# A change to a kernel

A Trainium2 kernel in raw Bass. Each change is traced through the code before it is run; then its result is given, and at the end why.

## The inputs

From the reference program:

~~~python
kernel_name = 'mk_gnn_ffn_d1_gnn_r8_95a2b8'
~~~

The reference program's inputs, by name, type and shape:

~~~text
x: float32 [12500, 256]
src: int32 [200000]
dst: int32 [200000]
edge_weight: float32 [200000]
L0_gnn_eps: float32 [1]
L0_gnn_W1: float32 [256, 256]
L0_gnn_b1: float32 [256]
L0_gnn_g1: float32 [256]
L0_gnn_be1: float32 [256]
L0_gnn_W2: float32 [256, 256]
L0_gnn_b2: float32 [256]
L0_gnn_g2: float32 [256]
L0_gnn_be2: float32 [256]
L0_ffn_W1: float32 [256, 1024]
L0_ffn_b1: float32 [1024]
L0_ffn_Wg: float32 [1024, 8]
L0_ffn_bg: float32 [8]
L0_ffn_Wd: float32 [8, 1024, 256]
L0_ffn_bd: float32 [8, 256]
~~~

## The kernel

This version passes the check below. Parts that the changes do not touch are left out, as marked.

~~~python
from contextlib import ExitStack
import concourse.bass as bass
from concourse import mybir
F32 = mybir.dt.float32
BF16 = mybir.dt.bfloat16
I32 = mybir.dt.int32
ALU = mybir.AluOpType
ACT = mybir.ActivationFunctionType
AX = mybir.AxisListType
P = 128
N = 12500
E = 200000
D = 256
DH = D // P
HID = 1024
KC = HID // P
NE = 8
EPS = 1e-5
CH = 4
CN = CH * P
NCH = -(-N // CN)
NPAD = NCH * CN
LAST = NCH - 1
# ... lines 24 to 32 left out
EGROUPS = ECOLS // G
PAIRS = -(-ETILES // (2 * G))
GROUPS = 2 * PAIRS
FULL_BLOCKS = E // (P * P)
REST = E - FULL_BLOCKS * P * P
REST_ROWS = REST // P
REST_LAST = REST % P
BN_COLS = 500
BN_N = N // BN_COLS
CAP = -(-(N + 2 * (P - 1)) // 8) * 8
PAIRS_E = NE // 2
NOWHERE = PAIRS_E * CAP
# ... lines 45 to 55 stand in the diff
    def __init__(self, eng, sem):
        self.eng, self.sem, self.n = eng, sem, 0
    def restart(self):
        self.eng.sem_clear(self.sem)
        self.n = 0
    def link(self, ins):
        self.n += 1
        ins.then_inc(self.sem, 1)
        self.eng.wait_ge(self.sem, self.n)
class Memory:
    def __init__(self, nc, ctx, phase):
        self.nc, self.ctx, self.phase = nc, ctx, phase
    def sb(self, name, shape, dt=F32):
        return self.ctx.enter_context(self.nc.sbuf_tensor(f"{self.phase}_{name}", shape, dt))
    def ps(self, name, shape, dt=F32):
        return self.ctx.enter_context(self.nc.psum_tensor(f"{self.phase}_{name}", shape, dt))
    def sem(self, name):
        return self.ctx.enter_context(self.nc.semaphore(f"{self.phase}_{name}"))
def prepare(nc, c, x, src, dst, weight, gnn_eps, table, accs, halves, edge_cols, bases, flag):
    with ExitStack() as ctx:
        m = Memory(nc, ctx, "prep")
        xt = m.sb("xt", [P, 2, CH, D])
        xn = m.sb("xn", [P, 2, CH, D])
        own = m.sb("own", [P, 2, CH, D])
        stats = m.sb("stats", [P, CH, 6])
        mv = m.sb("mv", [P, 2, CH, 2])
        var = m.sb("var", [P, CH, 1])
        std = m.sb("std", [P, 2, CH, 1])
        rstd = m.sb("rstd", [P, CH, 1])
# ... lines 85 to 101 left out
        rev = m.sb("rev", [P, NE], I32)
        turned = m.ps("turned", [P, 2048])
        turned2 = m.ps("turned2", [P, 2048])
        x_in = [m.sem(f"x_in{s}") for s in range(2)]
# ... lines 106 to 110 left out
        consts = m.sem("consts")
        iotas = m.sem("iotas")
        var_ready = m.sem("var_ready")
        std_ready = m.sem("std_ready")
        xn_ready = m.sem("xn_ready")
# ... lines 116 to 126 left out
        steps_sem = m.sem("steps")
        def chunk(t, i):
            return t[ds(i * CN, CN), :].rearrange("(j p) f -> p j f", p=P)
        def blocks(a):
            return a[0:FULL_BLOCKS * P * P].rearrange("(b q e) -> q b e", q=P, e=P)
        with nc.Block() as block:
            @block.sync
            def _(sp):
# ... lines 135 to 143 left out
                def load(i, s):
                    sp.dma_start(xt[:, s, :, :], chunk(x, i)).then_inc(x_in[s], 16)
                load(0, 0)
                load(1, 1)
                with sp.Fori(1, LAST // 2, 1) as i:
                    for s in range(2):
                        sp.wait_ge(xn_ready, 2 * i + s - 1)
                        load(2 * i + s, s)
                sp.wait_ge(slot_set, 1)
                full = (N - LAST * CN) // P
                part = (N - LAST * CN) % P
                sp.dma_start(xt[:, 0, 0:full, :],
                             x[LAST * CN:LAST * CN + full * P, :].rearrange("(j p) f -> p j f", p=P)).then_inc(x_in[0], 16)
                sp.dma_start(xt[0:part, 0, full, :], x[N - part:N, :]).then_inc(x_in[0], 16)
                sp.wait_ge(zero_set, 1)
                for t in accs[1:]:
                    sp.dma_start(t.rearrange("(p r) f -> p (r f)", p=P).rearrange("p (z w) -> p z w", z=ZRUNS),
                                 zeros[:].unsqueeze(1).to_broadcast([P, ZRUNS, ROWS * D // P // ZRUNS])).then_inc(zero_out, 16)
                for t in (table, accs[0]):
                    sp.dma_start(t[NPAD:ROWS, :], zeros[:, 0:D]).then_inc(zero_out, 16)
                sp.wait_ge(half_ready, 2)
                for h, half in enumerate((nhi, nlo)):
                    sp.dma_start(halves[h:h + 1, :].rearrange("o (b q e) -> (o q) b e", q=P, e=P),
                                 half[:, :, :]).then_inc(half_out, 16)
# ... lines 168 to 170 left out
            def _(pool):
# ... lines 172 to 178 left out
                pool.iota(rev[:], [[-1, NE]], base=NE, channel_multiplier=0).then_inc(iotas, 1)
            @block.scalar
            def _(act):
                act.wait_ge(consts, 1)
                def turn(i, s, before):
                    act.wait_ge(var_ready, i + 1)
                    act.activation(std[:, s], var[:], ACT.Sqrt).then_inc(std_ready, 1)
                    act.wait_ge(xn_ready, i + 1)
                    act.dma_start(chunk(table, i), xn[:, s]).then_inc(xn_out[s], 16)
                    if not isinstance(i, int) or i >= 2:
                        act.wait_ge(own_out[s], 16 * before)
                    act.activation(own[:, s], xn[:, s], ACT.Identity, scale=eps1[:, 0:1]).then_inc(own_ready, 1)
                    act.wait_ge(own_ready, i + 1)
                    act.dma_start(chunk(accs[0], i), own[:, s]).then_inc(own_out[s], 16)
# ... lines 193 to 198 left out
                for s in range(2):
                    act.wait_ge(xn_out[s], 16 * (LAST // 2 + 1 - s))
                    act.wait_ge(own_out[s], 16 * (LAST // 2 + 1 - s))
            @block.vector
            def _(dve):
# ... lines 204 to 215 left out
                dve.tensor_scalar(eps1[:], eps_in[:], 1.0, None, ALU.add).then_inc(consts, 1)
                dve.memset(c.joins[0:2, :], 1.0).then_inc(steps_sem, 1)
                dve.wait_ge(steps_sem, 1)
                dve.memset(c.joins[0:1, :], float(P)).then_inc(steps_sem, 1)
# ... lines 220 to 224 left out
                dve.sem_inc(half_ready, 1)
                steps.link(dve.tensor_scalar(nhalf[:], nsrc[:], P - 1, None, ALU.bitwise_and))
                steps.link(dve.tensor_copy(nlo[:], nhalf[:]))
                dve.sem_inc(half_ready, 1)
                dve.tensor_copy(nf[:], nsrc[:]).then_inc(flat_ready, 1)
                dve.tensor_copy(ng[:], ndst[:]).then_inc(flat_ready, 1)
                def turn(i, s, before):
                    steps.restart()
                    dve.wait_ge(x_in[s], 16 * (before + 1) if not isinstance(i, int) or i < LAST else 16 * (before + 2))
# ... lines 234 to 239 left out
                    dve.tensor_scalar(var[:], mv[:, s, :, 1:2], EPS, None, ALU.add).then_inc(var_ready, 1)
                    dve.wait_ge(std_ready, i + 1)
# ... lines 242 to 267 left out
                first = turned2[:, 0:EGROUPS]
# ... lines 269 to 287 left out
            def _(pe):
                def turn(to, a):
# ... lines 290 to 303 left out
def add_edges(nc, c, table, accs, halves, edge_cols, bases, flag):
    with ExitStack() as ctx:
# ... lines 306 to 334 left out
        pool_turn = m.sem("pool_turn")
        act_turn = m.sem("act_turn")
        sp_turn = m.sem("sp_turn")
        steps_sem = m.sem("steps")
        QUADS = G // 2
        PER = G // STREAMS
        def later(i, by):
            return not isinstance(i, int) or i >= by
# ... lines 343 to 348 left out
        with nc.Block() as block:
            @block.sync
            def _(sp):
# ... lines 352 to 372 left out
            def _(pool):
                general = pool.value_load(flag[0:1, 0:1], min_val=0, max_val=1)
                def gather(i, s):
# ... lines 376 to 379 left out
                    for t in range(G):
                        pool.indirect_dma_start(
                            out=gathered[:, s, t, :], out_offset=None, in_=table[:, :],
                            in_offset=bass.IndirectOffsetOnAxis(ap=node[:, s, t:t + 1], axis=0),
                        ).then_inc(gather_in, 16)
                def group(i, s, fast):
                    if not fast:
                        gather(i, s)
                    for t in range(G):
# ... lines 389 to 395 left out
                        pool.indirect_dma_start(
                            out=accs[t % STREAMS][:, :],
                            out_offset=bass.IndirectOffsetOnAxis(ap=target[:, s, t:t + 1], axis=0),
# ... lines 399 to 407 left out
            def _(dve):
# ... lines 409 to 445 left out
            def _(pe):
# ... lines 447 to 499 left out
            def _(act):
# ... lines 501 to 526 left out
        self.ident = m.sb("ident", [P, P])
        self.before = m.sb("before", [P, P])
        self.after = m.sb("after", [P, P], BF16)
# ... lines 530 to 532 left out
        self.rev = m.sb("rev", [P, NE])
        self.ones = m.sb("ones", [P, P])
        self.ones16 = m.sb("ones16", [P, P], BF16)
        self.joins = m.sb("joins", [2, P], BF16)
def linear(nc, c, accs, w1, b1, g1, be1, w2, b2, g2, be2, hid, scale, shift):
    with ExitStack() as ctx:
# ... lines 539 to 541 left out
        w_sb = m.sb("w_sb", [P, 2, DH, D])
        vec = m.sb("vec", [P, 2, 3, DH])
        stats = m.sb("stats", [P, DH, BN_N, 6])
        mv = m.sb("mv", [P, DH, 2])
        std = m.sb("std", [P, DH])
# ... lines 547 to 549 left out
        ps_t = m.ps("ps_t", [P, 2, DH, CN])
        ps_h = m.ps("ps_h", [P, 2, DH, CN])
        params_in = m.sem("params_in")
# ... lines 553 to 559 left out
        var_ready = m.sem("var_ready")
        std_ready = m.sem("std_ready")
        norm_ready = m.sem("norm_ready")
        act_turn = m.sem("act_turn")
        dve_turn = m.sem("dve_turn")
        sp_turn = m.sem("sp_turn")
        steps_sem = m.sem("steps")
        def columns(i):
            return hid[:, :, ds(i * CN, CN)]
        def all_chunks(eng, chunk):
            chunk(0, 0, 0)
            chunk(1, 1, 0)
            with eng.Fori(1, LAST // 2, 1) as i:
                chunk(2 * i, 0, i)
                chunk(2 * i + 1, 1, i)
            chunk(LAST, 0, LAST // 2)
        def second(i):
            return not isinstance(i, int) or i >= 2
        with nc.Block() as block:
            @block.sync
            def _(sp):
                for a, (w, vs) in enumerate(((w1, (b1, g1, be1)), (w2, (b2, g2, be2)))):
                    sp.dma_start(w_sb[:, a, :, :], w.rearrange("(k p) o -> p k o", p=P)).then_inc(params_in, 16)
                    for b, v in enumerate(vs):
                        for h in range(DH):
                            sp.dma_start(vec[:, a, b, h:h + 1], v[h * P:(h + 1) * P].rearrange("(p o) -> p o", o=1)).then_inc(params_in, 16)
                def chunk(i, s, before):
                    if second(i):
                        sp.wait_ge(turned, i - 1)
                        sp.sem_inc(sp_turn, 1)
                    for k in range(STREAMS):
                        sp.dma_start(parts[:, s, k, :, :],
                                     accs[k][ds(i * CN, CN), :].rearrange("(j p) f -> p j f", p=P)).then_inc(parts_in[s], 16)
                all_chunks(sp, chunk)
            @block.gpsimd
            def _(pool):
                def chunk(i, s, before):
                    pool.wait_ge(parts_in[s], 16 * STREAMS * (before + 1))
                    pool.tensor_tensor(parts[:, s, 2], parts[:, s, 2], parts[:, s, 3], ALU.add).then_inc(half_sum, 1)
                all_chunks(pool, chunk)
            @block.vector
            def _(dve):
                steps = Steps(dve, steps_sem)
                def records(i, base):
                    dve.wait_ge(hid_ready, DH * (base + i + 1))
                    dve.sem_inc(dve_turn, 1)
# ... lines 606 to 608 left out
                def chunk1(i, s, before):
                    steps.restart()
                    dve.wait_ge(parts_in[s], 16 * STREAMS * (before + 1))
# ... lines 612 to 617 left out
                def affine(a, sc, sh, base):
# ... lines 619 to 623 left out
                    dve.tensor_scalar(tmp[:], mv[:, :, 1], EPS, None, ALU.add).then_inc(var_ready, 1)
                    dve.wait_ge(std_ready, a + 1)
# ... lines 626 to 629 left out
                    dve.sem_inc(norm_ready, 1)
                dve.wait_ge(params_in, 16 * 2 * (1 + 3 * DH))
                all_chunks(dve, chunk1)
                affine(0, sc1, sh1, 0)
                dve.wait_ge(hid_ready, DH * NCH)
# ... lines 635 to 638 left out
            def _(pe):
                pe.wait_ge(params_in, 16 * 2 * (1 + 3 * DH))
                def turn(i, s):
# ... lines 642 to 673 left out
            def _(act):
                act.wait_ge(params_in, 16 * 2 * (1 + 3 * DH))
                def keep_turned(i, s):
# ... lines 677 to 679 left out
                    act.activation(hT[:, s], ps_t[:, s], ACT.Copy).then_inc(hT_ready, 1)
                def keep_hidden(i, s, a, base):
                    for o in range(DH):
                        act.wait_ge(hid_done, DH * (base + i) + o + 1)
                        act.sem_inc(act_turn, 1)
                        act.activation(hid[:, o, ds(i * CN, CN)], ps_h[:, s, o, :], ACT.Identity,
                                       bias=vec[:, a, 0, o:o + 1]).then_inc(hid_ready, 1)
                def norm(i, s):
                    act.wait_ge(hid_done, DH * (NCH + i - 1))
                    act.sem_inc(act_turn, 1)
                    for k in range(DH):
                        ins = act.activation(hT[:, s, k, :], hid[:, k, ds(i * CN, CN)], ACT.Relu,
                                             scale=sc1[:, k:k + 1], bias=sh1[:, k:k + 1])
                    ins.then_inc(hT_ready, 1)
# ... lines 694 to 704 left out
                act.wait_ge(var_ready, 1)
                act.activation(std[:], tmp[:], ACT.Sqrt).then_inc(std_ready, 1)
                act.wait_ge(norm_ready, 1)
                norm(0, 1)
                with act.Fori(0, LAST // 2, 1) as i:
                    norm(2 * i + 1, 0)
                    keep_hidden(2 * i, 1, 1, NCH)
                    norm(2 * i + 2, 1)
                    keep_hidden(2 * i + 1, 0, 1, NCH)
                keep_hidden(LAST, 1, 1, NCH)
                act.wait_ge(var_ready, 2)
                act.activation(std[:], tmp[:], ACT.Sqrt).then_inc(std_ready, 1)
def gate(nc, c, x, w1, b1, wg, bg, hid, scale, shift, regions, ends):
    with ExitStack() as ctx:
        m = Memory(nc, ctx, "gate")
        w_sb = m.sb("w_sb", [P, DH, HID])
        wg_sb = m.sb("wg_sb", [P, KC, NE])
        b_sb = m.sb("b_sb", [P, KC])
# ... lines 723 to 741 stand in the diff
        token = m.sb("token", [P, CH])
        token_i = m.sb("token_i", [P, CH], I32)
        real = m.sb("real", [P, CH])
        stray = m.sb("stray", [P, CH])
        first = m.sb("first", [P, NE])
        first_i = m.sb("first_i", [P, NE], I32)
        sign_i = m.sb("sign_i", [P, NE], I32)
# ... lines 749 to 768 stand in the diff
        h_done = m.sem("h_done")
        h_ready = m.sem("h_ready")
# ... lines 771 to 926 stand in the diff
                    for j in range(CH):
# ... lines 928 to 976 stand in the diff
        b_sb = m.sb("b_sb", [P, NE, D])
        none = m.sb("none", [P, PAY])
        tile_i = m.sb("tile_i", [P, TTILES], I32)
        tile_f = m.sb("tile_f", [P, TTILES])
        past = m.sb("past", [P, TTILES])
        row = m.sb("row", [P, TTILES])
        expert = m.sb("expert", [P, TTILES])
        row_i = m.sb("row_i", [P, TTILES], I32)
        expert_i = m.sb("expert_i", [P, TTILES], I32)
        first = m.sb("first", [P, NE], I32)
        ntiles = m.sb("ntiles", [P, NE], I32)
        ntiles_f = m.sb("ntiles_f", [P, NE])
        cum = m.sb("cum", [P, NE])
# ... lines 990 to 996 stand in the diff
        ps_t = m.ps("ps_t", [P, 2, KC, P])
        ps_y = m.ps("ps_y", [P, 2, 512])
        w_in = m.sem("w_in")
        iotas = m.sem("iotas")
# ... lines 1001 to 1009 stand in the diff
        pool_turn = m.sem("pool_turn")
# ... lines 1011 to 1018 stand in the diff
                tile(u, u, 0)
            with eng.Fori(1, FULL, 1) as i:
                for u in range(U):
                    tile(U * i + u, u, i)
            for u in range(TTILES - U * FULL):
                tile(U * FULL + u, u, FULL)
        def later(i, by):
            return not isinstance(i, int) or i >= by
        with nc.Block() as block:
            @block.sync
            def _(sp):
                sp.wait_ge(none_set, 1)
                for e in range(NE):
                    end = sp.value_load(ends[0:1, e:e + 1], min_val=0, max_val=NOWHERE - P)
                    sp.dma_start(regions[ds(end, P), :], none[:]).then_inc(none_out, 16)
                sp.dma_start(regions[NOWHERE:NOWHERE + P, :], none[:]).then_inc(none_out, 16)
                sp.dma_start(b_sb[:].rearrange("p e f -> p (e f)"), bd.rearrange("e f -> (e f)").partition_broadcast(P)).then_inc(w_in, 16)
                for e in range(NE):
                    sp.dma_start(w_sb[:, e, :, :], wd[e].rearrange("(k p) o -> p k o", p=P)).then_inc(w_in, 16)
# ... lines 1038 to 1048 stand in the diff
                pool.iota(tile_i[:], [[1, TTILES]], base=0, channel_multiplier=0).then_inc(iotas, 1)
                pool.iota(first[:], [[CAP, PAIRS_E], [CAP - P, 2]], base=0, channel_multiplier=0).then_inc(iotas, 1)
                pool.iota(sign_i[:], [[0, PAIRS_E], [-2, 2]], base=1, channel_multiplier=0).then_inc(iotas, 1)
                def tile(i, u, turn):
                    pool.wait_ge(res_ready, i + 1)
                    pool.sem_inc(pool_turn, 1)
                    pool.indirect_dma_start(
                        out=out[:, :], out_offset=bass.IndirectOffsetOnAxis(ap=token[:, u % 2, :], axis=0),
                        in_=res[:, u % 2, :], in_offset=None, bounds_check=N - 1, oob_is_err=False,
                    ).then_inc(out_done[u % 2], 16)
                all_tiles(pool, tile)
                pool.wait_ge(out_done[0], 16 * ((TTILES + 1) // 2))
                pool.wait_ge(out_done[1], 16 * (TTILES // 2))
            @block.scalar
            def _(act):
                def tile(i, u, turn):
                    s = u % 2
                    act.wait_ge(turned, i + 1)
# ... lines 1067 to 1072 stand in the diff
                steps = Steps(dve, steps_sem)
                steps.link(dve.memset(none[:], 0.0))
                dve.memset(none[:, PAY_TOKEN:PAY_TOKEN + 1], float(NO_TOKEN)).then_inc(none_set, 1)
                dve.wait_ge(iotas, 3)
                steps.link(dve.tensor_copy(sign[:], sign_i[:]))
                steps.link(dve.tensor_copy(tile_f[:], tile_i[:]))
                steps.link(dve.tensor_tensor(cum[:], ends[:], first[:], ALU.subtract))
                steps.link(dve.tensor_tensor(cum[:], cum[:], sign[:], ALU.mult))
                steps.link(dve.tensor_scalar(cum[:], cum[:], float(P - 1), None, ALU.add))
                steps.link(dve.tensor_copy(ntiles[:], cum[:]))
                steps.link(dve.tensor_scalar(ntiles[:], ntiles[:], 7, None, ALU.arith_shift_right))
# ... lines 1084 to 1099 left out
                steps.link(dve.tensor_copy(row_i[:], row[:]))
                steps.link(dve.tensor_scalar(expert_i[:], expert[:], float(NE - 1), None, ALU.min))
                dve.sem_inc(table_ready, 1)
                dve.wait_ge(w_in, 16 * (NE + 1))
                dve.sem_inc(dve_turn, 1)
                def tile(i, u, turn):
                    s = u % 2
                    steps.restart()
                    e = dve.value_load(expert_i[0:1, ds(i, 1)], min_val=0, max_val=NE - 1)
                    dve.wait_ge(y_done, i + 1)
                    if later(i, 2):
# ... lines 1111 to 1119 stand in the diff
                pe.wait_ge(table_ready, 1)
# ... lines 1121 to 1131 stand in the diff
                    pe.wait_ge(hT_ready, i + 1)
                    if later(i, 2):
                        pe.wait_ge(res_ready, i - 1)
                    for k in range(KC):
                        ins = pe.matmul(ps_y[:, s, 0:D], hT[:, s, k, :], w_sb[:, ds(e, 1), k, :].rearrange("p o f -> p (o f)"),
                                        start=(k == 0), stop=(k == KC - 1))
                    ins.then_inc(y_done, 1)
                turn_tile(0, 0, 0)
                for u in range(1, U):
                    turn_tile(u, u, 0)
# ... lines 1142 to 1150 left out
def gnn_ffn(nc, x, src, dst, edge_weight, gnn_eps, gnn_w1, gnn_b1, gnn_g1, gnn_be1, gnn_w2, gnn_b2, gnn_g2, gnn_be2,
# ... lines 1152 to 1155 left out
    regions = nc.dram_tensor("regions", [REGION_ROWS, PAY], F32).ap()
# ... lines 1157 to 1190 left out
~~~

## The check

Each version is built for the chip and then run in the instruction-level simulator with its race detector on. The run must end, and the outputs must be finite and agree with the reference within bounds. A version can fail by a data race, a semaphore race, a deadlock, NaN or inf, wrong values, a read of memory that it has not written, or a refusal by the build. The simulator fills memory that was never written with NaN and refuses most reads of bytes that still belong to an earlier tile. The race detector takes semaphore waits and drains, with what follows from them, as order. Queue order serves between TensorE's matmuls and transposes, except in the row-tile case below; on another engine it does not order a compute instruction's write after an earlier compute instruction's read, whatever the distance. It also counts as data races, when nothing orders them, two engines on one PSUM bank and 32-partition quadrant, reads included; two matmuls from different row tiles of one tiling mode into one bank and quadrant; and two Pool instructions in which different Q7 cores both read or both write the same 16 partitions, the cores being counted from each operand's start partition. A wait on an engine's compute instruction covers its earlier compute instructions. Most reads of SBUF or PSUM bytes last written under another tensor's name are refused, padding included.

## Change 1, to the kernel above

~~~diff
--- before.py
+++ after.py
@@ -45,11 +45,14 @@
 STRAY = NOWHERE + P
 REGION_ROWS = STRAY + CN
 PAY_X = HID
-PAY_PROB = HID + D
-PAY_TOKEN = PAY_PROB + 1
-PAY = PAY_PROB + 4
+PAY_GATE = HID + D
+PAY_TOKEN = PAY_GATE + NE
+PAY = PAY_TOKEN + 4
 NO_TOKEN = 1 << 20
 TTILES = N // P + NE
+COUNT_AT = 2
+PLACE_AT = 3
+XN_AT = 6
 def ds(start, size):
     return bass.ds(start, size)
 class Steps:
@@ -723,19 +726,16 @@
         bg_sb = m.sb("bg_sb", [P, NE])
         out2 = m.sb("out2", [P, DH, CN])
         xt = m.sb("xt", [P, CH, D])
+        x2 = m.sb("x2", [P, 2, CH, D])
         xn = m.sb("xn", [P, CH, D])
-        xnT = m.sb("xnT", [P, DH, CN])
+        xnT = m.sb("xnT", [P, 2, DH, CN])
         act_h = m.sb("act_h", [P, KC, CN])
-        pay = m.sb("pay", [P, CH, PAY])
+        pay = m.sb("pay", [P, 2, CH, PAY])
         stats = m.sb("stats", [P, CH, 6])
         mv = m.sb("mv", [P, CH, 2])
-        var = m.sb("var", [P, CH, 1])
-        std = m.sb("std", [P, CH, 1])
         rstd = m.sb("rstd", [P, CH, 1])
         logit = m.sb("logit", [P, CH, NE])
         best = m.sb("best", [P, CH])
-        expd = m.sb("expd", [P, CH, NE])
-        total = m.sb("total", [P, CH])
         key = m.sb("key", [P, CH, NE])
         chosen = m.sb("chosen", [P, CH, NE])
         chosen16 = m.sb("chosen16", [P, CH, NE], BF16)
@@ -749,20 +749,21 @@
         sign = m.sb("sign", [P, NE])
         place = m.sb("place", [P, CH, NE])
         where = m.sb("where", [P, CH])
-        where_i = m.sb("where_i", [P, CH], I32)
+        where_i = m.sb("where_i", [P, 2, CH], I32)
         ps_x = m.ps("ps_x", [P, CH, D])
         ps_h = m.ps("ps_h", [P, 2, CN])
         ps_b = m.ps("ps_b", [P, 2, CH, P])
-        ps_g = m.ps("ps_g", [P, CH, NE])
-        ps_p = m.ps("ps_p", [P, CH + 1, NE])
+        ps_g = m.ps("ps_g", [P, 512])
+        ps_p = m.ps("ps_p", [P, 512])
+        ps_gate = ps_g[:, 0:CH * NE].rearrange("p (j e) -> p j e", e=NE)
+        ps_place = ps_p[:, 0:(CH + 1) * NE].rearrange("p (j e) -> p j e", e=NE)
         params_in = m.sem("params_in")
         iotas = m.sem("iotas")
-        consts = m.sem("consts")
         x_in = m.sem("x_in")
         out2_ready = m.sem("out2_ready")
         turned_back = m.sem("turned_back")
-        var_ready = m.sem("var_ready")
-        std_ready = m.sem("std_ready")
+        moments_ready = m.sem("moments_ready")
+        rstd_ready = m.sem("rstd_ready")
         xn_ready = m.sem("xn_ready")
         xn_turned = m.sem("xn_turned")
         xnT_ready = m.sem("xnT_ready")
@@ -771,156 +772,197 @@
         back_done = m.sem("back_done")
         back_ready = m.sem("back_ready")
         logit_done = m.sem("logit_done")
-        logit_ready = m.sem("logit_ready")
-        exp_ready = m.sem("exp_ready")
         chosen_ready = m.sem("chosen_ready")
         place_done = m.sem("place_done")
-        pay_ready = m.sem("pay_ready")
-        sent = m.sem("sent")
+        where_ready = m.sem("where_ready")
+        x2_copied = m.sem("x2_copied")
+        sent = [m.sem(f"sent{s}") for s in range(2)]
         act_turn = m.sem("act_turn")
         pool_turn = m.sem("pool_turn")
         steps_sem = m.sem("steps")
         PARAMS = 3 + KC
         def all_chunks(eng, chunk):
-            chunk(0)
-            with eng.Fori(1, LAST, 1) as i:
-                chunk(i)
-            chunk(LAST)
-        def later(i):
-            return not isinstance(i, int) or i >= 1
+            chunk(0, 0, 0)
+            chunk(1, 1, 0)
+            with eng.Fori(1, LAST // 2, 1) as i:
+                chunk(2 * i, 0, i)
+                chunk(2 * i + 1, 1, i)
+            chunk(LAST, 0, LAST // 2)
+        def later(i, by=1):
+            return not isinstance(i, int) or i >= by
+        def is_last(i):
+            return isinstance(i, int) and i == LAST
         with nc.Block() as block:
             @block.sync
             def _(sp):
+                def load(i):
+                    if later(i):
+                        sp.wait_ge(moments_ready, i)
+                    sp.dma_start(xt[:, 0, :], x[ds(i * CN, P), :]).then_inc(x_in, 16)
+                    if is_last(i):
+                        part = N - LAST * CN - P
+                        sp.dma_start(xt[0:part, 1, :], x[N - part:N, :]).then_inc(x_in, 16)
+                    else:
+                        sp.dma_start(xt[:, 1:CH, :], x[ds(i * CN + P, CN - P), :].rearrange("(j p) f -> p j f", p=P)).then_inc(x_in, 16)
+                load(0)
                 sp.dma_start(w_sb[:], w1.rearrange("(k p) o -> p k o", p=P)).then_inc(params_in, 16)
                 sp.dma_start(wg_sb[:], wg.rearrange("(k p) o -> p k o", p=P)).then_inc(params_in, 16)
                 sp.dma_start(bg_sb[:], bg.partition_broadcast(P)).then_inc(params_in, 16)
                 for k in range(KC):
                     sp.dma_start(b_sb[:, k:k + 1], b1[k * P:(k + 1) * P].rearrange("(p o) -> p o", o=1)).then_inc(params_in, 16)
-                def chunk(i):
-                    if later(i):
-                        sp.wait_ge(var_ready, i)
-                    if isinstance(i, int) and i == LAST:
-                        full, part = divmod(N - LAST * CN, P)
-                        sp.dma_start(xt[:, 0:full, :],
-                                     x[LAST * CN:LAST * CN + full * P, :].rearrange("(j p) f -> p j f", p=P)).then_inc(x_in, 16)
-                        sp.dma_start(xt[0:part, full, :], x[N - part:N, :]).then_inc(x_in, 16)
-                    else:
-                        sp.dma_start(xt[:], x[ds(i * CN, CN), :].rearrange("(j p) f -> p j f", p=P)).then_inc(x_in, 16)
-                all_chunks(sp, chunk)
+                load(1)
+                with sp.Fori(2, LAST, 1) as i:
+                    load(i)
+                load(LAST)
             @block.gpsimd
             def _(pool):
                 pool.iota(token_i[:], [[P, CH]], base=0, channel_multiplier=1).then_inc(iotas, 1)
                 pool.iota(first_i[:], [[CAP, PAIRS_E], [CAP - 1, 2]], base=0, channel_multiplier=0).then_inc(iotas, 1)
                 pool.iota(sign_i[:], [[0, PAIRS_E], [-2, 2]], base=1, channel_multiplier=0).then_inc(iotas, 1)
-                def chunk(i):
-                    pool.wait_ge(pay_ready, i + 1)
-                    pool.wait_ge(back_ready, KC * (i + 1))
+                def norm(i):
+                    pool.wait_ge(moments_ready, i + 1)
+                    if later(i):
+                        pool.wait_ge(xn_ready, i)
+                    pool.sem_inc(pool_turn, 1)
+                    pool.tensor_scalar(rstd[:], mv[:, :, 1:2], EPS, -0.5, ALU.add, ALU.pow).then_inc(rstd_ready, 1)
+                def send(i, s, before):
+                    pool.wait_ge(where_ready, i + 1)
                     pool.sem_inc(pool_turn, 1)
                     for j in range(CH):
                         pool.indirect_dma_start(
                             out=regions[:, :],
-                            out_offset=bass.IndirectOffsetOnAxis(ap=where_i[:, j:j + 1], axis=0),
-                            in_=pay[:, j, :], in_offset=None,
-                        ).then_inc(sent, 16)
+                            out_offset=bass.IndirectOffsetOnAxis(ap=where_i[:, s, j:j + 1], axis=0),
+                            in_=pay[:, s, j, :], in_offset=None,
+                        ).then_inc(sent[s], 16)
+                def chunk(i, s, before):
+                    if not is_last(i):
+                        norm(i + 1)
+                    if later(i):
+                        send(i - 1, 1 - s, None)
+                    if later(i, 2):
+                        pool.wait_ge(sent[s], 16 * CH * before)
+                        pool.sem_inc(pool_turn, 1)
+                    pool.tensor_copy(pay[:, s, :, PAY_X:PAY_X + D], x2[:, s]).then_inc(x2_copied, 1)
+                norm(0)
                 all_chunks(pool, chunk)
-                pool.wait_ge(sent, 16 * CH * NCH)
+                send(LAST, 0, None)
+                for s in range(2):
+                    pool.wait_ge(sent[s], 16 * CH * (LAST // 2 + 1 - s))
             @block.scalar
             def _(act):
                 act.wait_ge(params_in, 16 * PARAMS)
-                act.wait_ge(consts, 1)
-                def chunk(i):
+                def second_output(i):
                     if later(i):
                         act.wait_ge(turned_back, i)
-                    act.sem_inc(act_turn, 1)
+                        act.sem_inc(act_turn, 1)
                     for k in range(DH):
                         ins = act.activation(out2[:, k, :], hid[:, k, ds(i * CN, CN)], ACT.Relu,
                                              scale=scale[:, k:k + 1], bias=shift[:, k:k + 1])
                     ins.then_inc(out2_ready, 1)
-                    act.wait_ge(var_ready, i + 1)
-                    act.activation(std[:], var[:], ACT.Sqrt).then_inc(std_ready, 1)
+                def keep_xnT(i, s):
                     act.wait_ge(xn_turned, i + 1)
-                    act.activation(xnT[:], ps_x[:].rearrange("p c f -> p (c f)").rearrange("p (k n) -> p k n", k=DH), ACT.Copy).then_inc(xnT_ready, 1)
+                    act.activation(xnT[:, s], ps_x[:].rearrange("p c f -> p (c f)").rearrange("p (k n) -> p k n", k=DH),
+                                   ACT.Copy).then_inc(xnT_ready, 1)
+                def chunk(i, s, before):
+                    if not is_last(i):
+                        second_output(i + 1)
                     for k in range(KC):
                         act.wait_ge(h_done, KC * i + k + 1)
-                        if k == 0 and later(i):
-                            act.wait_ge(logit_done, i)
-                            act.wait_ge(back_done, KC * i)
                         act.activation(act_h[:, k, :], ps_h[:, k % 2, :], ACT.Gelu, bias=b_sb[:, k:k + 1]).then_inc(h_ready, 1)
-                    act.wait_ge(logit_ready, i + 1)
-                    act.activation(expd[:], logit[:], ACT.Exp).then_inc(exp_ready, 1)
+                        if k == XN_AT and not is_last(i):
+                            keep_xnT(i + 1, 1 - s)
+                second_output(0)
+                keep_xnT(0, 0)
                 all_chunks(act, chunk)
             @block.vector
             def _(dve):
                 steps = Steps(dve, steps_sem)
-                dve.memset(pay[:, :, PAY_TOKEN:PAY], 0.0)
+                dve.memset(pay[:, :, :, PAY_TOKEN:PAY], 0.0)
                 dve.wait_ge(iotas, 3)
                 steps.link(dve.tensor_copy(sign[:], sign_i[:]))
                 steps.link(dve.tensor_copy(token[:], token_i[:]))
                 steps.link(dve.tensor_scalar(stray[:], token[:], float(STRAY), None, ALU.add))
                 steps.link(dve.tensor_copy(first[:], first_i[:]))
-                dve.wait_ge(params_in, 16 * PARAMS)
-                dve.sem_inc(consts, 1)
-                def chunk(i):
-                    steps.restart()
-                    if isinstance(i, int) and i == LAST:
-                        dve.wait_ge(x_in, 16 * (LAST + 2))
-                    else:
-                        dve.wait_ge(x_in, 16 * (i + 1))
+                wide = [P, CH, NE]
+                def residual(i, s):
+                    dve.wait_ge(x_in, 32 * (i + 1))
                     dve.wait_ge(turned_back, i + 1)
-                    if later(i):
-                        dve.wait_ge(sent, 16 * CH * i)
-                    steps.link(dve.tensor_tensor(pay[:, :, PAY_X:PAY_X + D], xt[:], ps_x[:], ALU.add))
+                    if later(i, 2):
+                        dve.wait_ge(x2_copied, i - 1)
+                    steps.link(dve.tensor_tensor(x2[:, s], xt[:], ps_x[:], ALU.add))
                     for j in range(CH):
-                        ins = dve.bn_stats(stats[:, j, :], pay[:, j, PAY_X:PAY_X + D])
+                        ins = dve.bn_stats(stats[:, j, :], x2[:, s, j, :])
                     steps.link(ins)
                     for j in range(CH):
                         ins = dve.bn_aggr(mv[:, j, :], stats[:, j, :])
-                    steps.link(ins)
-                    dve.tensor_scalar(var[:], mv[:, :, 1:2], EPS, None, ALU.add).then_inc(var_ready, 1)
-                    dve.wait_ge(std_ready, i + 1)
-                    steps.link(dve.reciprocal(rstd[:], std[:]))
+                    ins.then_inc(moments_ready, 1)
+                def normalise(i, s):
+                    dve.wait_ge(rstd_ready, i + 1)
+                    if later(i):
+                        dve.wait_ge(xn_turned, i)
                     for j in range(CH):
-                        ins = dve.tensor_scalar(xn[:, j, :], pay[:, j, PAY_X:PAY_X + D], mv[:, j, 0:1],
+                        ins = dve.tensor_scalar(xn[:, j, :], x2[:, s, j, :], mv[:, j, 0:1],
                                                 rstd[:, j, 0:1], ALU.subtract, ALU.mult)
                     ins.then_inc(xn_ready, 1)
+                def keep_back(i, s, k, before):
+                    if k == 0 and later(i, 2):
+                        dve.wait_ge(sent[s], 16 * CH * before)
+                    dve.wait_ge(back_done, KC * i + k + 1)
+                    dve.tensor_copy(pay[:, s, :, k * P:(k + 1) * P], ps_b[:, k % 2, :, :]).then_inc(back_ready, 1)
+                def choose(i, s):
+                    gates = pay[:, s, :, PAY_GATE:PAY_GATE + NE]
+                    dve.wait_ge(logit_done, i + 1)
+                    steps.link(dve.tensor_tensor(logit[:], ps_gate, bg_sb[:].unsqueeze(1).to_broadcast(wide), ALU.add))
+                    steps.link(dve.tensor_reduce(best[:], logit[:], AX.X, ALU.max))
+                    steps.link(dve.tensor_tensor(gates, logit[:], best[:].unsqueeze(2).to_broadcast(wide), ALU.subtract))
+                    dve.tensor_copy(pay[:, s, :, PAY_TOKEN], token[:])
+                    steps.link(dve.scalar_tensor_tensor(key[:], gates, 0.0, c.rev[:].unsqueeze(1).to_broadcast(wide),
+                                                        ALU.is_ge, ALU.mult))
+                    steps.link(dve.tensor_reduce(best[:], key[:], AX.X, ALU.max))
+                    steps.link(dve.tensor_tensor(chosen[:], key[:], best[:].unsqueeze(2).to_broadcast(wide), ALU.is_equal))
+                    if is_last(i):
+                        steps.link(dve.tensor_scalar(real[:], token[:], float(N), None, ALU.is_lt))
+                        steps.link(dve.tensor_tensor(chosen[:], chosen[:], real[:].unsqueeze(2).to_broadcast(wide), ALU.mult))
+                    dve.tensor_tensor(chosen16[:], chosen[:], sign[:].unsqueeze(1).to_broadcast(wide), ALU.mult).then_inc(chosen_ready, 1)
+                    steps.link(dve.tensor_scalar(token[:], token[:], float(CN), None, ALU.add))
+                def find_places(i, s):
+                    dve.wait_ge(place_done, i + 1)
+                    steps.link(dve.tensor_tensor(place[:], ps_place[:, 0:CH, :], first[:].unsqueeze(1).to_broadcast(wide), ALU.add))
+                    steps.link(dve.tensor_tensor(place[:], place[:], chosen[:], ALU.mult))
+                    if is_last(i):
+                        steps.link(dve.tensor_reduce(where[:], place[:], AX.X, ALU.add))
+                        steps.link(dve.tensor_scalar(real[:], real[:], -1.0, 1.0, ALU.mult, ALU.add))
+                        steps.link(dve.tensor_tensor(real[:], real[:], stray[:], ALU.mult))
+                        steps.link(dve.tensor_tensor(where_i[:, s, :], where[:], real[:], ALU.add))
+                    else:
+                        steps.link(dve.tensor_reduce(where[:], place[:], AX.X, ALU.add))
+                        steps.link(dve.tensor_copy(where_i[:, s, :], where[:]))
+                    steps.link(dve.tensor_tensor(first[:], first[:], ps_place[:, CH, :], ALU.add))
+                    dve.sem_inc(where_ready, 1)
+                def chunk(i, s, before):
+                    steps.restart()
+                    if not is_last(i):
+                        residual(i + 1, 1 - s)
                     for k in range(KC):
-                        dve.wait_ge(back_done, KC * i + k + 1)
-                        dve.tensor_copy(pay[:, :, k * P:(k + 1) * P], ps_b[:, k % 2, :, :]).then_inc(back_ready, 1)
-                    dve.wait_ge(logit_done, i + 1)
-                    wide = [P, CH, NE]
-                    steps.link(dve.tensor_tensor(logit[:], ps_g[:], bg_sb[:].unsqueeze(1).to_broadcast(wide), ALU.add))
-                    steps.link(dve.tensor_reduce(best[:], logit[:], AX.X, ALU.max))
-                    steps.link(dve.tensor_tensor(logit[:], logit[:], best[:].unsqueeze(2).to_broadcast(wide), ALU.subtract))
-                    dve.sem_inc(logit_ready, 1)
-                    steps.link(dve.tensor_scalar(key[:], logit[:], 0.0, None, ALU.is_ge))
-                    steps.link(dve.tensor_tensor(key[:], key[:], c.rev[:].unsqueeze(1).to_broadcast(wide), ALU.mult))
-                    steps.link(dve.tensor_reduce(best[:], key[:], AX.X, ALU.max))
-                    dve.tensor_tensor(chosen[:], key[:], best[:].unsqueeze(2).to_broadcast(wide), ALU.is_equal)
-                    steps.link(dve.tensor_scalar(real[:], token[:], float(N), None, ALU.is_lt))
-                    steps.link(dve.tensor_tensor(chosen[:], chosen[:], real[:].unsqueeze(2).to_broadcast(wide), ALU.mult))
-                    dve.tensor_tensor(chosen16[:], chosen[:], sign[:].unsqueeze(1).to_broadcast(wide), ALU.mult).then_inc(chosen_ready, 1)
-                    dve.wait_ge(exp_ready, i + 1)
-                    steps.link(dve.tensor_reduce(total[:], expd[:], AX.X, ALU.add))
-                    dve.reciprocal(pay[:, :, PAY_PROB], total[:])
-                    dve.tensor_copy(pay[:, :, PAY_TOKEN], token[:])
-                    dve.wait_ge(place_done, i + 1)
-                    steps.link(dve.tensor_tensor(place[:], ps_p[:, 0:CH, :], first[:].unsqueeze(1).to_broadcast(wide), ALU.add))
-                    steps.link(dve.tensor_tensor(place[:], place[:], chosen[:], ALU.mult))
-                    steps.link(dve.tensor_reduce(where[:], place[:], AX.X, ALU.add))
-                    steps.link(dve.tensor_scalar(real[:], real[:], -1.0, 1.0, ALU.mult, ALU.add))
-                    steps.link(dve.tensor_tensor(real[:], real[:], stray[:], ALU.mult))
-                    steps.link(dve.tensor_tensor(where_i[:], where[:], real[:], ALU.add))
-                    dve.sem_inc(pay_ready, 1)
-                    dve.tensor_tensor(first[:], first[:], ps_p[:, CH, :], ALU.add)
-                    steps.link(dve.tensor_scalar(token[:], token[:], float(CN), None, ALU.add))
+                        keep_back(i, s, k, before)
+                        if k == 1 and not is_last(i):
+                            normalise(i + 1, 1 - s)
+                        if k == PLACE_AT and later(i):
+                            find_places(i - 1, 1 - s)
+                    choose(i, s)
+                steps.restart()
+                residual(0, 0)
+                normalise(0, 0)
+                dve.wait_ge(params_in, 16 * PARAMS)
                 all_chunks(dve, chunk)
+                find_places(LAST, 0)
                 steps.restart()
                 steps.link(dve.tensor_scalar(sign[:], sign[:], 0.5 * (P - 1), -0.5 * (P - 1), ALU.mult, ALU.add))
                 steps.link(dve.tensor_tensor(ends[:], first[:], sign[:], ALU.add))
             @block.tensor
             def _(pe):
                 pe.wait_ge(params_in, 16 * PARAMS)
-                def chunk(i):
+                def turn_back(i):
                     pe.wait_ge(out2_ready, i + 1)
                     if later(i):
                         pe.wait_ge(xnT_ready, i)
@@ -928,49 +970,63 @@
                         for k in range(DH):
                             ins = pe.transpose(ps_x[:, j, k * P:(k + 1) * P], out2[:, k, j * P:(j + 1) * P], c.ident[:])
                     ins.then_inc(turned_back, 1)
+                def turn_xn(i):
                     pe.wait_ge(xn_ready, i + 1)
                     flat = ps_x[:].rearrange("p c f -> p (c f)")
                     for k in range(DH):
                         for j in range(CH):
                             ins = pe.transpose(flat[:, k * CN + j * P:k * CN + (j + 1) * P], xn[:, j, k * P:(k + 1) * P], c.ident[:])
                     ins.then_inc(xn_turned, 1)
-                    pe.wait_ge(xnT_ready, i + 1)
-                    def back(k):
-                        pe.wait_ge(h_ready, KC * i + k + 1)
-                        if k >= 2 or later(i):
-                            pe.wait_ge(back_ready, KC * i + k - 1)
-                        for j in range(CH):
-                            ins = pe.transpose(ps_b[:, k % 2, j, :], act_h[:, k, j * P:(j + 1) * P], c.ident[:])
-                        ins.then_inc(back_done, 1)
+                def back(i, k):
+                    pe.wait_ge(h_ready, KC * i + k + 1)
+                    if k >= 2 or later(i):
+                        pe.wait_ge(back_ready, KC * i + k - 1)
+                    for j in range(CH):
+                        ins = pe.transpose(ps_b[:, k % 2, j, :], act_h[:, k, j * P:(j + 1) * P], c.ident[:])
+                    ins.then_inc(back_done, 1)
+                def count(i):
+                    pe.wait_ge(chosen_ready, i + 1)
+                    if later(i):
+                        pe.wait_ge(where_ready, i)
+                    for j in range(CH + 1):
+                        for b in range(min(j, CH)):
+                            ins = pe.matmul(ps_place[:, j, :], c.ones16[:], chosen16[:, b, :],
+                                            start=(b == 0), stop=(j == CH and b == CH - 1))
+                        if j < CH:
+                            ins = pe.matmul(ps_place[:, j, :], c.after[:], chosen16[:, j, :], start=(j == 0), stop=True)
+                    ins.then_inc(place_done, 1)
+                def chunk(i, s, before):
                     for k in range(KC):
+                        if k == 0:
+                            pe.wait_ge(xnT_ready, i + 1)
                         if k >= 2 or later(i):
                             pe.wait_ge(h_ready, KC * i + k - 1)
                         for q in range(DH):
-                            ins = pe.matmul(ps_h[:, k % 2, :], w_sb[:, q, k * P:(k + 1) * P], xnT[:, q, :],
+                            ins = pe.matmul(ps_h[:, k % 2, :], w_sb[:, q, k * P:(k + 1) * P], xnT[:, s, q, :],
                                             start=(q == 0), stop=(q == DH - 1))
                         ins.then_inc(h_done, 1)
                         if k >= 1:
-                            back(k - 1)
-                    back(KC - 1)
+                            back(i, k - 1)
+                        if k == 0 and not is_last(i):
+                            turn_back(i + 1)
+                        if k == COUNT_AT and later(i):
+                            count(i - 1)
+                        if k == XN_AT and not is_last(i):
+                            turn_xn(i + 1)
+                    back(i, KC - 1)
                     if later(i):
-                        pe.wait_ge(logit_ready, i)
+                        pe.wait_ge(chosen_ready, i)
                     for j in range(CH):
                         for k in range(KC):
-                            ins = pe.matmul(ps_g[:, j, :], act_h[:, k, j * P:(j + 1) * P], wg_sb[:, k, :],
+                            ins = pe.matmul(ps_gate[:, j, :], act_h[:, k, j * P:(j + 1) * P], wg_sb[:, k, :],
                                             start=(k == 0), stop=(k == KC - 1))
                     ins.then_inc(logit_done, 1)
-                    pe.wait_ge(chosen_ready, i + 1)
-                    if later(i):
-                        pe.wait_ge(pay_ready, i)
-                    for j in range(CH + 1):
-                        for b in range(min(j, CH)):
-                            ins = pe.matmul(ps_p[:, j, :], c.ones16[:], chosen16[:, b, :],
-                                            start=(b == 0), stop=(j == CH and b == CH - 1))
-                        if j < CH:
-                            ins = pe.matmul(ps_p[:, j, :], c.after[:], chosen16[:, j, :], start=(j == 0), stop=True)
-                    ins.then_inc(place_done, 1)
+                turn_back(0)
+                turn_xn(0)
                 all_chunks(pe, chunk)
+                count(LAST)
 def experts(nc, c, wd, bd, regions, ends, out):
+    SLOTS = 6
     with ExitStack() as ctx:
         m = Memory(nc, ctx, "exp")
         w_sb = m.sb("w_sb", [P, NE, KC, D])
@@ -990,7 +1046,10 @@
         sign_i = m.sb("sign_i", [P, NE], I32)
         sign = m.sb("sign", [P, NE])
         offset = m.sb("offset", [P, NE])
-        pay = m.sb("pay", [P, 3, PAY])
+        expd = m.sb("expd", [P, 2, NE])
+        total = m.sb("total", [P, 2, 1])
+        prob = m.sb("prob", [P, 2, 1])
+        pay = m.sb("pay", [P, SLOTS, PAY])
         hT = m.sb("hT", [P, 2, KC, P])
         res = m.sb("res", [P, 2, D])
         token = m.sb("token", [P, 2, 1], I32)
@@ -1001,9 +1060,10 @@
         none_set = m.sem("none_set")
         none_out = m.sem("none_out")
         table_ready = m.sem("table_ready")
-        pay_in = [m.sem(f"pay_in{s}") for s in range(3)]
+        pay_in = [m.sem(f"pay_in{s}") for s in range(SLOTS)]
         turned = m.sem("turned")
         hT_ready = m.sem("hT_ready")
+        total_ready = m.sem("total_ready")
         y_done = m.sem("y_done")
         res_ready = m.sem("res_ready")
         out_done = [m.sem(f"out_done{s}") for s in range(2)]
@@ -1011,8 +1071,7 @@
         dve_turn = m.sem("dve_turn")
         sp_turn = m.sem("sp_turn")
         steps_sem = m.sem("steps")
-        U = 6
-        TURNS = -(-TTILES // U)
+        U = SLOTS
         FULL = TTILES // U
         def all_tiles(eng, tile):
             for u in range(U):
@@ -1038,11 +1097,11 @@
                 sp.wait_ge(none_out, 16 * (NE + 1))
                 sp.wait_ge(table_ready, 1)
                 def tile(i, u, turn):
-                    if later(i, 3):
-                        sp.wait_ge(res_ready, i - 2)
+                    if later(i, SLOTS):
+                        sp.wait_ge(res_ready, i - SLOTS + 1)
                         sp.sem_inc(sp_turn, 1)
                     at = sp.value_load(row_i[0:1, ds(i, 1)], min_val=0, max_val=NOWHERE)
-                    sp.dma_start(pay[:, u % 3, :], regions[ds(at, P), :]).then_inc(pay_in[u % 3], 16)
+                    sp.dma_start(pay[:, u % SLOTS, :], regions[ds(at, P), :]).then_inc(pay_in[u % SLOTS], 16)
                 all_tiles(sp, tile)
             @block.gpsimd
             def _(pool):
@@ -1067,6 +1126,10 @@
                     if later(i, 2):
                         act.wait_ge(y_done, i - 1)
                     act.activation(hT[:, s], ps_t[:, s], ACT.Copy).then_inc(hT_ready, 1)
+                    if later(i, 2):
+                        act.wait_ge(res_ready, i - 1)
+                    act.activation(expd[:, s, :], pay[:, u % SLOTS, PAY_GATE:PAY_GATE + NE], ACT.Exp,
+                                   accum_out=total[:, s, :]).then_inc(total_ready, 1)
                 all_tiles(act, tile)
             @block.vector
             def _(dve):
@@ -1111,9 +1174,12 @@
                         dve.wait_ge(out_done[s], 16 * (3 * turn + u // 2))
                     dve.sem_inc(dve_turn, 1)
                     steps.link(dve.tensor_tensor(res[:, s, :], ps_y[:, s, 0:D], b_sb[:, ds(e, 1), :].rearrange("p o f -> p (o f)"), ALU.add))
-                    dve.tensor_copy(token[:, s, :], pay[:, u % 3, PAY_TOKEN:PAY_TOKEN + 1])
-                    dve.scalar_tensor_tensor(res[:, s, :], res[:, s, :], pay[:, u % 3, PAY_PROB:PAY_PROB + 1],
-                                             pay[:, u % 3, PAY_X:PAY_X + D], ALU.mult, ALU.add).then_inc(res_ready, 1)
+                    dve.tensor_copy(token[:, s, :], pay[:, u % SLOTS, PAY_TOKEN:PAY_TOKEN + 1])
+                    dve.wait_ge(total_ready, i + 1)
+                    dve.sem_inc(dve_turn, 1)
+                    steps.link(dve.reciprocal(prob[:, s, :], total[:, s, :]))
+                    dve.scalar_tensor_tensor(res[:, s, :], res[:, s, :], prob[:, s, :],
+                                             pay[:, u % SLOTS, PAY_X:PAY_X + D], ALU.mult, ALU.add).then_inc(res_ready, 1)
                 all_tiles(dve, tile)
             @block.tensor
             def _(pe):
@@ -1121,11 +1187,11 @@
                 pe.wait_ge(w_in, 16 * (NE + 1))
                 def turn_tile(i, u, turn):
                     s = u % 2
-                    pe.wait_ge(pay_in[u % 3], 16 * (2 * turn + u // 3 + 1))
+                    pe.wait_ge(pay_in[u % SLOTS], 16 * (turn + 1))
                     if later(i, 2):
                         pe.wait_ge(hT_ready, i - 1)
                     for k in range(KC):
-                        ins = pe.transpose(ps_t[:, s, k, :], pay[:, u % 3, k * P:(k + 1) * P], c.ident[:])
+                        ins = pe.transpose(ps_t[:, s, k, :], pay[:, u % SLOTS, k * P:(k + 1) * P], c.ident[:])
                     ins.then_inc(turned, 1)
                 def multiply(i, s):
                     e = pe.value_load(expert_i[0:1, ds(i, 1)], min_val=0, max_val=NE - 1)
~~~

### Trace

1. Hunks in order.
- Constants: `PAY_PROB` goes; `PAY_GATE` = 1280, `PAY_TOKEN` = 1288, `PAY` = 1292; `COUNT_AT`, `PLACE_AT`, `XN_AT` arrive.
- Gate buffers: `x2` is new; `xnT`, `pay` and `where_i` gain two slots; `var`, `std`, `expd`, `total` go; `ps_g` and `ps_p` become 512 columns wide.
- Gate semaphores: `moments_ready`, `rstd_ready`, `where_ready`, `x2_copied`, `sent[2]` replace `consts`, `var_ready`, `std_ready`, `logit_ready`, `exp_ready`, `pay_ready`, `sent`.
- Gate bodies: SP loads in two pieces; Pool computes `rstd`, copies `x2` into `pay` and sends one chunk late; ACT, DVE and PE are skewed across chunks.
- Experts: six `pay` slots, with Exp, sum and reciprocal done per tile.

2. Chunks: `NCH` = 25, `LAST` = 24. `all_chunks` gives 0, 1, then pairs 2..23, then 24 in slot 0 with `before` = 12. Load 24 puts 128 rows in `xt[:, 0, :]` and 12500 - 12288 - 128 = 84 rows in `xt[0:84, 1, :]`; the rest of `xt` holds finite old rows. Each load is two DMAs, so `32 * (i + 1)` counts fully. `load(i)` waits `moments_ready >= i`, after residual i-1 had seen the whole previous load, so two loads never share `x_in` in flight.

3. PSUM: `ps_x`, `ps_h` and `ps_b` take two banks each, `ps_g` and `ps_p` one each, eight in all. Does PE overwrite `ps_x` too early? `turn_back(i + 1)` waits `xnT_ready >= i + 1`, after ACT read it; `turn_xn(i + 1)` waits `xn_ready`, after the residual read. `ps_gate` is guarded by `chosen_ready >= i`, `ps_place` by `where_ready >= i`. The accumulation groups in `ps_place` run one after another, so clearing the bank's bits does not cut an open group. Closed.

4. ACT lost its waits on `logit_done` and `back_done` before rewriting `act_h`. Gelu (i, 0) waits `h_done >= 8*i + 1`. That PE instruction follows the back transposes and gate matmuls of chunk i-1, and the Trainium skill's tensor engine page says matmuls complete in program order. `xnT[:, 1 - s]` is rewritten after `xn_turned` from PE chunk i, later than its readers in chunk i-1. Closed.

5. Deadlock trial, middle chunk i = 10. ACT runs `second_output(11)`; PE runs h(0) and `turn_back(11)`; DVE `residual(11)` needs `x2_copied >= 10`, supplied by Pool chunk 9. Pool chunk 9 needs `where_ready >= 9`, signalled in DVE chunk 9. Pool chunk 10 then runs `norm(11)`; DVE normalises after k = 1, PE turns `xn` at k = 6, and ACT takes it after Gelu 6. `count(9)` at PE k = 2 needs `chosen_ready >= 10`, from the end of DVE chunk 9. No cycle.

6. DVE buffers. `mv`: Pool's read in `norm(i)` precedes `rstd_ready`, which `normalise(i)` waits for before `residual(i + 1)`; DVE's own reads are covered through `xn_ready`, `turn_xn`, `xnT_ready` and `turned_back`. `xn` waits for `xn_turned >= i`. `where_i` and the gate bytes of slot s are rewritten after `keep_back` waited `sent[s] >= 64 * before`; at i = 24 that is 768, meaning chunks 0, 2, ..., 22. `steps.restart()` always follows a link whose wait was met. `find_places(i - 1)` uses `chosen` before `choose(i)` replaces it, and the stray branch is taken only for 24. Closed.

7. Pool's new operands: `tensor_copy` into `pay[:, s, :, PAY_X:PAY_X + D]` and `tensor_scalar` on `mv` are SBUF only and start at partition 0, so the cores match. Is `x2` written before the copy? In chunk i, `norm(i + 1)` waits `moments_ready >= i + 2`; in chunk 24, the earlier `norm(24)` waited for 25. Overwriting `pay` waits `sent[s]`. Closed.

8. The reverse edge: what shows that the Pool copy has landed before the indirect DMA reads `in_=pay[:, s, j, :]`? The whole 1292-wide row, `PAY_X` included, is read. The copy increments `x2_copied`; `send` waits only for `pool.wait_ge(where_ready, i + 1)`. The Trainium skill's DMA page has engines consuming descriptors without waiting on semaphores themselves, and its GPSIMD page says that an instruction's completion does not hold back the next Pool instruction. Queue order is therefore not enough.
For a middle chunk there is an indirect path. Before `send(10)`, Pool chunk 11 runs `norm(12)`, which waits `moments_ready >= 13`; `residual(12)` waited `x2_copied >= 11`, covering copy 10. For `send(22)`, Pool chunk 23 runs `norm(24)` and `residual(24)` waited `x2_copied >= 23`, covering copy 22.

9. The tail. Pool chunk 23 runs `norm(24)`, `send(22)`, then copy 23 into slot 1. Pool chunk 24 skips `norm` because of `if not is_last(i)` and goes to `send(23)`, waiting `where_ready >= 24`. That comes from `find_places(23)` in DVE chunk 24, where `residual(25)` is skipped too, so no instruction waits `x2_copied >= 24`.
Could another chain carry it? DVE chunk 24 waits `sent[0] >= 768`, which rests on `send(22)`, issued before copy 23. `back_done`, `place_done`, `chosen_ready` and PE's and ACT's semaphores depend on Pool only through work issued before copy 23. Does `sent[0]` in Pool chunk 24 help? It stands after `send(23)` and counts slot 0. `pool.sem_inc(pool_turn, 1)` is no completion: the Trainium skill's PSUM page says that sequencer-only semaphore instructions wait for dispatch, not completion.
So copy 23's write and `send(23)`'s DMA read of the same SBUF bytes are unordered.

10. `send(24)` after the loop has the same gap: copy 24 is issued, then only `where_ready >= 25` is awaited, and `find_places(24)` waits for PE's `count(24)` alone. No wait reaches 25 on `x2_copied`. Two chunks are exposed.

11. Experts: `pay_in` expects 16 * (turn + 1) with i = 6 * turn + u; `TTILES` = 105, `FULL` = 17, remainder 3 in slots 0..2. SP reuses a slot after `res_ready >= i - 5`, so tile i-6 is finished, ACT's gate read included because DVE waited `total_ready`. ACT rewrites `expd` and `total` after `res_ready >= i - 1`. Rows of `none` have gates 0 and a sum of 8, finite. `prob` matches 1 / sum exp(logit - best). Closed.

12. Space: gate holds roughly 93 KiB beside `hid`. Whether `hid` still lives during experts is set in lines left out, so no total is formed there.

13. Weighing: the skew is otherwise carefully guarded. The expected failure is in the drained tail, where the order of Pool's copy before its own DMA was borrowed from `norm` and `residual`, both skipped at the end. It is missing in the dependency graph on every schedule, though in time the copy probably finishes first. A detector that goes by semaphores should report it. The reservation is that it may credit Pool's own issue order for this read after write.

Verdict before the run: it fails with a data race (chance of passing: 27 in 100).

### Result

The version was refused by the build.

~~~text
AssertionError: tensor_scalar on nc.gpsimd: op0=add and op1=pow must each be one of bypass, add, subtract, mult, max, min, is_equal, is_gt, is_ge, is_le, is_lt, the Pool engine's TENSOR_SCALAR op set (neuron-cc: NCC_IXCG966 "Instruction engine check failed (Pool)"; a bit-vector op pair is a Vector-engine-only form there, NCC_IBIR766). not_equal and the bit-vector ops run on nc.vector.tensor_scalar; divide, pow, mod and abs_max on neither engine's tensor_scalar
  line 1239, in gnn_ffn: gate(nc, c, x, ffn_w1, ffn_b1, ffn_wg, ffn_bg, hid, scale, shift, regions, ends)
  line 817, in gate: @block.gpsimd
  line 846, in _: norm(0)
  line 827, in norm: pool.tensor_scalar(rstd[:], mv[:, :, 1:2], EPS, -0.5, ALU.add, ALU.pow).then_inc(rstd_ready, 1)
~~~

## Trying a fix

The message refuses `pool.tensor_scalar` in `norm` (line 827, reached from `norm(0)`): `op1=pow` is outside the Pool op set, while `op0=add` is allowed. The change added this line in place of the ScalarE `Sqrt` and `dve.reciprocal`. The message also bars `pow` on `nc.vector.tensor_scalar`, so moving the line to VectorE cures nothing. No other printed line uses `pow`. The repair has to supply the inverse root: Pool keeps the add of `EPS`, ACT takes `Sqrt` in place under a new `std_ready`, and DVE takes the reciprocal before using `rstd`. Separately, steps 8 to 10 of the trace show `send` reading `pay` without a wait for Pool's own copy in chunks 23 and 24; `send(i)` therefore waits `x2_copied >= i + 1`.

~~~diff
--- before.py
+++ after.py
@@ -764,4 +764,5 @@
         turned_back = m.sem("turned_back")
         moments_ready = m.sem("moments_ready")
+        std_ready = m.sem("std_ready")
         rstd_ready = m.sem("rstd_ready")
         xn_ready = m.sem("xn_ready")
@@ -825,6 +826,7 @@
                         pool.wait_ge(xn_ready, i)
                     pool.sem_inc(pool_turn, 1)
-                    pool.tensor_scalar(rstd[:], mv[:, :, 1:2], EPS, -0.5, ALU.add, ALU.pow).then_inc(rstd_ready, 1)
+                    pool.tensor_scalar(rstd[:], mv[:, :, 1:2], EPS, None, ALU.add).then_inc(rstd_ready, 1)
                 def send(i, s, before):
+                    pool.wait_ge(x2_copied, i + 1)
                     pool.wait_ge(where_ready, i + 1)
                     pool.sem_inc(pool_turn, 1)
@@ -860,4 +862,7 @@
                                              scale=scale[:, k:k + 1], bias=shift[:, k:k + 1])
                     ins.then_inc(out2_ready, 1)
+                def root(i):
+                    act.wait_ge(rstd_ready, i + 1)
+                    act.activation(rstd[:], rstd[:], ACT.Sqrt).then_inc(std_ready, 1)
                 def keep_xnT(i, s):
                     act.wait_ge(xn_turned, i + 1)
@@ -870,7 +875,10 @@
                         act.wait_ge(h_done, KC * i + k + 1)
                         act.activation(act_h[:, k, :], ps_h[:, k % 2, :], ACT.Gelu, bias=b_sb[:, k:k + 1]).then_inc(h_ready, 1)
+                        if k == 1 and not is_last(i):
+                            root(i + 1)
                         if k == XN_AT and not is_last(i):
                             keep_xnT(i + 1, 1 - s)
                 second_output(0)
+                root(0)
                 keep_xnT(0, 0)
                 all_chunks(act, chunk)
@@ -898,5 +906,6 @@
                     ins.then_inc(moments_ready, 1)
                 def normalise(i, s):
-                    dve.wait_ge(rstd_ready, i + 1)
+                    dve.wait_ge(std_ready, i + 1)
+                    steps.link(dve.reciprocal(rstd[:], rstd[:]))
                     if later(i):
                         dve.wait_ge(xn_turned, i)
~~~

No `pow` remains. The chain `moments_ready`, `rstd_ready`, `std_ready`, `xn_ready`, with the `steps.link` on the reciprocal, orders every use of `rstd`, so no buffer is added. `root(i + 1)` after Gelu 1 needs `residual(i + 1)`, which rests on `turn_back(i + 1)` at PE k = 0 and on no later Gelu, so no cycle appears. The added wait orders each copy before its send. The risk left is a fault that the build refusal hid: a space total, another refused form or a race in the skew. Chance of passing: 72 in 100.

The patched version passed the check.

The run confirms that no refused op is left and that the new `std_ready` chain builds and runs clean; the patched version was not run on a chip. For the check, the patch cures the fault. It gives up computing `rstd` on Pool alone: ACT and DVE take part again. The `x2_copied` wait was not tested alone. It closes the gap for chunks 23 and 24, and for middle chunks repeats order already there.

## Why change 1 failed

The rule comes from the build's message: Pool's `tensor_scalar` takes a fixed set of ops for `op0` and `op1`, `pow` is in neither Pool's nor VectorE's, and the build refuses such an op before any order or value is looked at. Shapes, semaphores and data play no part. Before the change these lines were safe because the add stood alone in a VectorE `tensor_scalar`, and the root and the reciprocal had instructions of their own.

On a chip. The build refuses this version, so no program exists and nothing reaches a chip.

The trace in hindsight. Step 7 went wrong. It passed the new Pool `tensor_scalar` on `mv` as "SBUF only" starting at partition 0, checking memory and cores but not the operations. The printed `ALU.add, ALU.pow` showed an op that appears nowhere in the printed code before the change. That was reason to ask whether Pool accepts `pow`; the full list of accepted ops is known from the message. The verdict after step 13 was right that the version fails, but it named a data race where the build refused an op.

The other finding, in steps 8 to 10, was never run by itself, since the build stopped first and the patched version already has the wait. By the code, nothing printed in the failing version makes `send(23)` or `send(24)` wait for its own `x2` copy. Whether the detector would have reported it, the reservation in step 13, stays open.

Step 7's point that `norm` orders the copy after the write of `x2` holds, and the patched version keeps it, because `norm` still waits for `moments_ready`.

To carry over. When a change moves arithmetic to another engine or folds it into one instruction, check each ALU op against what that engine's instruction accepts, as well as the operands' memory and partitions. An op that the printed passing kernel uses nowhere, here `pow` on Pool, needs that check first.
